# Folding the router and label-adapter weights: the router product computed in transposed tiles, and the per-label sum moved to the vector engine

A Trainium2 kernel in raw Bass, reviewed for correctness before it was run.

## The reference

~~~python
import numpy as np
import jax
import jax.numpy as jnp
def _softmax(x, axis=-1):
    return jax.nn.softmax(x, axis=axis)
def _gelu(x):
    return jax.nn.gelu(x, approximate=True)
def _silu(x):
    return jax.nn.silu(x)
def _sigmoid(x):
    return jax.nn.sigmoid(x)
def _layernorm(x, axis=-1, eps=1e-05):
    m = jnp.mean(x, axis=axis, keepdims=True)
    v = jnp.var(x, axis=axis, keepdims=True)
    return (x - m) / jnp.sqrt(v + eps)
def _scatter_add(tgt, idx, src, axis=0):
    return tgt.at[idx].add(src)
def _segment_sum(src, seg, n):
    return jax.ops.segment_sum(src, seg, n)
kernel_name = 'mk_adaln_attn_ffn_d1_seqx_r8_f1234f'
def setup_inputs(seed: int=0):
    np.random.seed(seed)
    _w = jnp.asarray
    def _rec_inputs():
        import jax
        import jax.numpy as jnp
        _rk = jax.random.key(seed)
        x = -0.000125 + 0.9999 * jax.random.normal(jax.random.fold_in(_rk, 1), (32, 32, 512), jnp.float32)
        _lenS = 32 - jax.random.randint(jax.random.fold_in(_rk, 7), (32,), 0, max(1, 32 // 4) + 1, jnp.int32)
        _lenS2 = 32 - jax.random.randint(jax.random.fold_in(_rk, 8), (32,), 0, max(1, 32 // 4) + 1, jnp.int32)
        itok_B_0_23 = jax.random.randint(jax.random.fold_in(_rk, 11), (32,), 0, 24, jnp.int32)
        itok_B_0_2 = jax.random.randint(jax.random.fold_in(_rk, 12), (32,), 0, 3, jnp.int32)
        return (x, itok_B_0_23, itok_B_0_2)
    x, itok_B_0_23, itok_B_0_2 = _rec_inputs()
    def _L0_cond_setup():
        import jax, jax.numpy as jnp
        import numpy as np
        R = 16
        ALPHA = 32
        SCALING = ALPHA / R
        SLOTS = 32
        IN_F = 512
        OUT_F = 512
        B, T = (8, 128)
        key = jax.random.key(seed)
        k1, k2, k3, k4, k5, k6 = jax.random.split(key, 6)
        x = jax.random.normal(k1, (B, T, IN_F), dtype=jnp.float32)
        adapter_mapping = jax.random.randint(k2, (B,), 0, SLOTS, dtype=jnp.int32)
        W = jax.random.normal(k3, (OUT_F, IN_F), dtype=jnp.float32) * 0.02
        b = jax.random.normal(k4, (OUT_F,), dtype=jnp.float32) * 0.02
        lora_As = jax.random.normal(k5, (SLOTS, IN_F, R), dtype=jnp.float32) * 0.02
        lora_Bs = jax.random.normal(k6, (SLOTS, R, OUT_F), dtype=jnp.float32) * 0.02
        return {'x': x, 'adapter_mapping': adapter_mapping, 'W': W, 'b': b, 'lora_As': lora_As, 'lora_Bs': lora_Bs}
    _L0_cond_all = _L0_cond_setup()
    _L0_cond_in = {k: v for k, v in _L0_cond_all.items() if k in ('W', 'b', 'lora_As', 'lora_Bs')}
    del _L0_cond_all
    def _L0_attn_setup():
        import jax, jax.numpy as jnp
        import numpy as np
        D_IN = 512
        D_OUT = 512
        HEADS = 32
        KV_GROUPS = 8
        HEAD_DIM = D_OUT // HEADS
        GROUP_SIZE = HEADS // KV_GROUPS
        CONTEXT_LEN = 512
        ROPE_BASE = 10000.0
        BATCH, TOKENS = (1, 256)
        def _rope_tables(context_length, head_dim, theta_base):
            inv_freq = 1.0 / theta_base ** (np.arange(0, head_dim, 2)[:head_dim // 2].astype(np.float32) / head_dim)
            pos = np.arange(context_length, dtype=np.float32)
            angles = pos[:, None] * inv_freq[None, :]
            angles = np.concatenate([angles, angles], axis=1)
            return (jnp.asarray(np.cos(angles), jnp.float32), jnp.asarray(np.sin(angles), jnp.float32))
        def _apply_rope(x, cos, sin):
            hd = x.shape[-1]
            x1, x2 = (x[..., :hd // 2], x[..., hd // 2:])
            rotated = jnp.concatenate([-x2, x1], axis=-1)
            return x * cos + rotated * sin
        key = jax.random.key(seed)
        kx, kq, kk, kv, ko = jax.random.split(key, 5)
        s = 0.02
        x = jax.random.normal(kx, (BATCH, TOKENS, D_IN), jnp.float32)
        Wq = jax.random.normal(kq, (D_IN, D_OUT), jnp.float32) * s
        Wk = jax.random.normal(kk, (D_IN, KV_GROUPS * HEAD_DIM), jnp.float32) * s
        Wv = jax.random.normal(kv, (D_IN, KV_GROUPS * HEAD_DIM), jnp.float32) * s
        Wo = jax.random.normal(ko, (D_OUT, D_OUT), jnp.float32) * s
        cos, sin = _rope_tables(CONTEXT_LEN, HEAD_DIM, ROPE_BASE)
        return {'x': x, 'Wq': Wq, 'Wk': Wk, 'Wv': Wv, 'Wo': Wo, 'cos': cos, 'sin': sin}
    _L0_attn_all = _L0_attn_setup()
    _L0_attn_in = {k: v for k, v in _L0_attn_all.items() if k in ('Wq', 'Wk', 'Wv', 'Wo', 'cos', 'sin')}
    del _L0_attn_all
    def _L0_cond2_setup():
        import jax, jax.numpy as jnp
        import numpy as np
        B, S, D_IN, D_OUT = (4, 256, 512, 512)
        R, NUM_LABELERS = (32, 5)
        LORA_SCALING = 16 / 32
        key = jax.random.key(seed)
        k1, k2, k3, k4, k5 = jax.random.split(key, 5)
        x = jax.random.normal(k1, (B, S, D_IN), dtype=jnp.float32)
        labeler_index = jax.random.randint(k2, (B,), 0, NUM_LABELERS, dtype=jnp.int64)
        W = jax.random.normal(k3, (D_OUT, D_IN), dtype=jnp.float32) * 0.02
        lora_A = jax.random.normal(k4, (NUM_LABELERS, D_IN, R), dtype=jnp.float32) * 0.02
        lora_B_w = jax.random.normal(k5, (D_OUT, R), dtype=jnp.float32) * 0.02
        return {'x': x, 'labeler_index': labeler_index, 'W': W, 'lora_A': lora_A, 'lora_B_w': lora_B_w}
    _L0_cond2_all = _L0_cond2_setup()
    _L0_cond2_in = {k: v for k, v in _L0_cond2_all.items() if k in ('W', 'lora_A', 'lora_B_w')}
    del _L0_cond2_all
    def _L0_ffn_setup():
        import jax, jax.numpy as jnp
        import numpy as np
        LORA_SCALE = 16.0 / jnp.sqrt(16.0)
        TOP_K = 2
        key = jax.random.key(seed)
        k1, k2, k3, k4 = jax.random.split(key, 4)
        B_, S, D, O, E, R = (4, 256, 512, 512, 4, 16)
        x = jax.random.normal(k1, (B_, S, D), dtype=jnp.float32)
        router_w = jax.random.normal(k2, (E, D), dtype=jnp.float32) * 0.02
        A = jax.random.normal(k3, (E, R, D), dtype=jnp.float32) * 0.02
        B = jax.random.normal(k4, (O,), dtype=jnp.float32)
        B = jax.random.normal(k4, (E, O, R), dtype=jnp.float32) * 0.02
        return {'x': x, 'router_w': router_w, 'A': A, 'B': B}
    _L0_ffn_all = _L0_ffn_setup()
    _L0_ffn_in = {k: v for k, v in _L0_ffn_all.items() if k in ('router_w', 'A', 'B')}
    del _L0_ffn_all
    return {'x': x, 'itok_B_0_23': itok_B_0_23, 'itok_B_0_2': itok_B_0_2, 'L0_cond_W': _L0_cond_in['W'], 'L0_cond_b': _L0_cond_in['b'], 'L0_cond_lora_As': _L0_cond_in['lora_As'], 'L0_cond_lora_Bs': _L0_cond_in['lora_Bs'], 'L0_attn_Wq': _L0_attn_in['Wq'], 'L0_attn_Wk': _L0_attn_in['Wk'], 'L0_attn_Wv': _L0_attn_in['Wv'], 'L0_attn_Wo': _L0_attn_in['Wo'], 'L0_attn_cos': _L0_attn_in['cos'], 'L0_attn_sin': _L0_attn_in['sin'], 'L0_cond2_W': _L0_cond2_in['W'], 'L0_cond2_lora_A': _L0_cond2_in['lora_A'], 'L0_cond2_lora_B_w': _L0_cond2_in['lora_B_w'], 'L0_ffn_router_w': _L0_ffn_in['router_w'], 'L0_ffn_A': _L0_ffn_in['A'], 'L0_ffn_B': _L0_ffn_in['B']}
def reference(x, itok_B_0_23, itok_B_0_2, L0_cond_W, L0_cond_b, L0_cond_lora_As, L0_cond_lora_Bs, L0_attn_Wq, L0_attn_Wk, L0_attn_Wv, L0_attn_Wo, L0_attn_cos, L0_attn_sin, L0_cond2_W, L0_cond2_lora_A, L0_cond2_lora_B_w, L0_ffn_router_w, L0_ffn_A, L0_ffn_B):
    import jax
    import jax.numpy as jnp
    def _L0_cond_ref(x, adapter_mapping, W, b, lora_As, lora_Bs):
        import jax, jax.numpy as jnp
        import numpy as np
        R = 16
        ALPHA = 32
        SCALING = ALPHA / R
        SLOTS = 32
        IN_F = 512
        OUT_F = 512
        B, T = (8, 128)
        base_out = jnp.einsum('bti,oi->bto', x, W) + b
        A = lora_As[adapter_mapping]
        Bm = lora_Bs[adapter_mapping]
        lora_h = jnp.einsum('bti,bir->btr', x, A)
        lora_out = jnp.einsum('btr,bro->bto', lora_h, Bm)
        return base_out + lora_out * SCALING
    def _L0_attn_ref(x, Wq, Wk, Wv, Wo, cos, sin):
        import jax, jax.numpy as jnp
        import numpy as np
        D_IN = 512
        D_OUT = 512
        HEADS = 32
        KV_GROUPS = 8
        HEAD_DIM = D_OUT // HEADS
        GROUP_SIZE = HEADS // KV_GROUPS
        CONTEXT_LEN = 512
        ROPE_BASE = 10000.0
        BATCH, TOKENS = (1, 256)
        def _rope_tables(context_length, head_dim, theta_base):
            inv_freq = 1.0 / theta_base ** (np.arange(0, head_dim, 2)[:head_dim // 2].astype(np.float32) / head_dim)
            pos = np.arange(context_length, dtype=np.float32)
            angles = pos[:, None] * inv_freq[None, :]
            angles = np.concatenate([angles, angles], axis=1)
            return (jnp.asarray(np.cos(angles), jnp.float32), jnp.asarray(np.sin(angles), jnp.float32))
        def _apply_rope(x, cos, sin):
            hd = x.shape[-1]
            x1, x2 = (x[..., :hd // 2], x[..., hd // 2:])
            rotated = jnp.concatenate([-x2, x1], axis=-1)
            return x * cos + rotated * sin
        B, T, _ = x.shape
        q = (x @ Wq).reshape(B, T, HEADS, HEAD_DIM).transpose(0, 2, 1, 3)
        k = (x @ Wk).reshape(B, T, KV_GROUPS, HEAD_DIM).transpose(0, 2, 1, 3)
        v = (x @ Wv).reshape(B, T, KV_GROUPS, HEAD_DIM).transpose(0, 2, 1, 3)
        cos_t, sin_t = (cos[:T], sin[:T])
        q = _apply_rope(q, cos_t, sin_t)
        k = _apply_rope(k, cos_t, sin_t)
        qg = q.reshape(B, KV_GROUPS, GROUP_SIZE, T, HEAD_DIM)
        scores = jnp.einsum('bgptd,bgsd->bgpts', qg, k)
        causal = jnp.triu(jnp.ones((T, T), bool), k=1)
        scores = jnp.where(causal, -jnp.inf, scores)
        weights = jax.nn.softmax(scores / jnp.sqrt(jnp.float32(HEAD_DIM)), axis=-1)
        ctx = jnp.einsum('bgpts,bgsd->bgptd', weights, v)
        ctx = ctx.reshape(B, HEADS, T, HEAD_DIM).transpose(0, 2, 1, 3).reshape(B, T, D_OUT)
        return ctx @ Wo
    def _L0_cond2_ref(x, labeler_index, W, lora_A, lora_B_w):
        import jax, jax.numpy as jnp
        import numpy as np
        B, S, D_IN, D_OUT = (4, 256, 512, 512)
        R, NUM_LABELERS = (32, 5)
        LORA_SCALING = 16 / 32
        base = jnp.einsum('bsi,oi->bso', x, W)
        labelers_A = lora_A[labeler_index]
        low = jnp.einsum('bsi,bir->bsr', x, labelers_A)
        delta = jnp.einsum('bsr,or->bso', low, lora_B_w) * LORA_SCALING
        return base + delta
    def _L0_ffn_ref(x, router_w, A, B):
        import jax, jax.numpy as jnp
        import numpy as np
        LORA_SCALE = 16.0 / jnp.sqrt(16.0)
        TOP_K = 2
        D = x.shape[-1]
        flat = x.reshape(-1, D)
        logits = flat @ router_w.T
        topk_vals, topk_idx = jax.lax.top_k(logits, TOP_K)
        sparse = jnp.full_like(logits, -jnp.inf)
        rows = jnp.arange(logits.shape[0])[:, None]
        sparse = sparse.at[rows, topk_idx].set(topk_vals)
        gates = jax.nn.softmax(sparse, axis=-1)
        mid = jnp.einsum('tf,erf->ter', flat, A)
        all_deltas = jnp.einsum('ter,eor->teo', mid, B) * LORA_SCALE
        delta = jnp.einsum('te,teo->to', gates, all_deltas)
        return delta.reshape(*x.shape[:-1], -1)
    x = x + _L0_attn_ref(_L0_cond_ref(x, itok_B_0_23, L0_cond_W, L0_cond_b, L0_cond_lora_As, L0_cond_lora_Bs), L0_attn_Wq, L0_attn_Wk, L0_attn_Wv, L0_attn_Wo, L0_attn_cos, L0_attn_sin)
    x = x + _L0_ffn_ref(_L0_cond2_ref(x, itok_B_0_2, L0_cond2_W, L0_cond2_lora_A, L0_cond2_lora_B_w), L0_ffn_router_w, L0_ffn_A, L0_ffn_B)
    return x
_drawn_inputs = setup_inputs
def setup_inputs(seed=0):
    import zlib
    import numpy as np
    out = dict(_drawn_inputs(seed))
    spreads = {}
    factors = {'L0_cond_b': 8.0,
     'L0_cond_lora_As': 8.0,
     'L0_cond_lora_Bs': 8.0,
     'L0_attn_Wq': 8.0,
     'L0_attn_Wk': 8.0,
     'L0_attn_cos': 8.0,
     'L0_attn_sin': 8.0,
     'L0_cond2_lora_A': 7.624,
     'L0_cond2_lora_B_w': 7.707}
    for name, (base, spread) in spreads.items():
        noise = np.random.default_rng([zlib.crc32(name.encode()), seed]).standard_normal(out[name].shape)
        drawn = base * np.exp(spread * noise) if base else spread * noise
        out[name] = jnp.asarray(drawn.astype(out[name].dtype))
    for name, factor in factors.items():
        out[name] = (out[name] * factor).astype(out[name].dtype)
    return out
~~~

## The kernel before

This version passed the check below.

Parts that the change does not touch are left out, as marked.

~~~python
from contextlib import ExitStack
import numpy as np
import concourse.bass as bass
from concourse import mybir
F32 = mybir.dt.float32
F32R = mybir.dt.float32r
I32 = mybir.dt.int32
ALU = mybir.AluOpType
ACT = mybir.ActivationFunctionType
AX = mybir.AxisListType
P = 128
B, T, D = 32, 32, 512
KT = D // P
G = 4
SEQ = B // G
TOK = SEQ * T
TT = TOK // P
HD, NG, PH = 16, 8, 4
R1, R2 = 16, 32
SLOTS, LABELS = 32, 5
E, R = 4, 16
EW = E * R + E
PAIRS = SEQ // 2
NEG = -3.0e38
STEPS = 9
POOL_SLOTS, ACT_SLOTS = 3, 2
C_ID, C_SEL, C_CAUSAL, C_KG, C_SLOT, C_LABEL, C_TRI, C_SIGN, C_N = 0, 128, 384, 416, 420, 428, 432, 464, 465
M_CS, M_BIAS, M_SMALL = 0, 2 * T, 2 * T + KT
M_N = M_SMALL + C_N - C_CAUSAL
# ... lines 30 to 49 left out
def program(nc, xt, xn, idt, wt, wq, wkv, wo, w2, mix_in, small_in, lA, lB, consts, out):
    ctx = ExitStack()
    with ctx:
        def sb(name, shape, dt=F32):
            return ctx.enter_context(nc.sbuf_tensor(name, shape, dt))
        def sem(name):
            return ctx.enter_context(nc.semaphore(name))
        K = sb("K", [P, C_CAUSAL])
        mix = sb("mixed", [P, M_N])
        ids = sb("ids", [1, 2, B], I32)
        Wn = sb("Wn", [P, KT, D])
        W2 = Wn
        WT = [sb(f"WT{i}", [P, KT, D], F32R) for i in "hl"]
        Wqn = sb("Wqn", [P, KT, D])
# ... lines 64 to 67 left out
        BT = [sb("BTh", [P, D], F32R),
              sb("BTl", [P, D], F32R)]
        RL = sb("RL", [P, LABELS, KT, EW])
        RS = sb("RS", [P, SEQ, KT, EW])
# ... lines 72 to 76 left out
        yS = [sb(f"yT{i}", [P, KT, TOK], F32R) for i in "hl"]
        qx = sb("qx", [P, PH, TOK])
        kx = sb("kx", [P, TOK])
        kv = sb("kv", [P, 2, TOK])
        qkc = sb("qkc", [P, PH + 1, TOK])
        qks = sb("qks", [P, PH + 1, TOK])
        sin2 = sb("sin2", [P, T])
        qr = sb("qr", [P, SEQ, PH, T])
        kr = sb("kr", [P, TOK])
        Kbd = sb("Kbd", [P, SEQ, NG // 2, T])
        Vbd = sb("Vbd", [P, SEQ, 2, 2 * HD])
        sm = sb("sm", [P, 2, 2 * NG, T])
        C4 = sm[:].rearrange("p i a b -> p (i a b)")[:, 0:4 * EW].rearrange("p (l n) -> p l n", l=4)
        mx = sb("mx", [P, PAIRS, 2 * NG])
        ex = sb("ex", [P, PAIRS, 2 * NG, T])
        su = sb("su", [P, PAIRS, 2 * NG])
        ri = sb("ri", [P, PAIRS, 2 * NG])
        PT = sb("PT", [P, 2, 4, P])
        RTT = PT[0:EW].rearrange("p i s n -> p (i s n)")[:, 0:D]
        cT = [sb(f"cT{i}", [P, PH, SEQ, T], F32R) for i in "hl"]
        xres = sb("xres", [P, TT, D])
        x1 = sb("x1", [P, 2, TT, D])
        xG = [x1[:, i].rearrange("p t (k n) -> p (t k) n", k=2) for i in range(2)]
        early = x1[:].rearrange("p a t d -> p (a t d)")
        RAT = early[:, W_RAT:W_BW].rearrange("p (c n) -> p c n", c=KT)
        Bw4 = early[:, W_BW:W_A2T].rearrange("p (c m) -> p c m", c=KT)
        A2T = early[:, W_A2T:W_BT].rearrange("p (i k m) -> p i k m", i=2, k=KT)
        Btn = RS[:].rearrange("p s k n -> p (s k n)")[:, 0:D]
        x1T = sb("x1T", [P, TT, KT, P])
        Wkvn = x1T[:].rearrange("p t (k n) m -> p (t k) n m", n=2)
        still = sb("still", [P, P])
        mid = sb("mid", [P, TT, EW])
        m1 = sb("m1", [P, TT])
        lm = sb("lm", [P, TT, E])
        above = sb("above", [P, TT, E, 2, E])
        rk = sb("rk", [P, TT, E])
        le = sb("le", [P, TT, E])
        gw = sb("gw", [P, TT, E])
        gs = sb("gs", [P, TT])
        gr = sb("gr", [P, TT])
        mg = sb("mg", [P, TT, 2, E * R])
        mgT = sb("mgT", [P, TT, P], F32R)
        bank = [ctx.enter_context(nc.psum_tensor(f"bank{i}", [P, 512], F32)) for i in range(8)]
        FR, SMALL, SC, YB, ZB, XB = bank[0:2], bank[2], bank[3:5], bank[5], bank[6], bank[7]
        d_ids, d_K, d_mix, d_kv, d_o, d_w2, d_small, d_bt, d_xres, d_rs, d_slot_pool, d_slot_act = map(
            sem, "d_ids d_K d_mix d_kv d_o d_w2 d_small d_bt d_xres d_rs d_slot_pool d_slot_act".split())
        d_W = [sem(f"d_W{k}") for k in range(KT)]
        d_q = [sem(f"d_q{k}") for k in range(2)]
        d_x = [[sem(f"d_x{i}{h}") for h in range(2)] for i in range(3)]
        d_out = [sem(f"d_out{i}") for i in range(2)]
        d_slot = [sem(f"d_slot{i}") for i in range(2)]
        RTT_ps, RTT_sb, C4_ps, C4_sb, RL_ps, RL_sb, BT_h, zeroed, signed, blank = map(
            sem, "RTT_ps RTT_sb C4_ps C4_sb RL_ps RL_sb BT_h zeroed signed blank".split())
        WT_h, WT_l, Wq_h, Wq_l, Wkv_h, Wkv_l, Wo_h, Wo_l, BT_l, xT_h, xT_l, yT_h, yT_l, cT_l = map(
            sem, "WT_h WT_l Wq_h Wq_l Wkv_h Wkv_l Wo_h Wo_l BT_l xT_h xT_l yT_h yT_l cT_l".split())
        h_ps, h_sb, y_half, y_ps, q_ps, q_sb, kv_ps, kv_sb, kx_sb, k_sin, q_sin, k_cos, q_cos = map(
            sem, "h_ps h_sb y_half y_ps q_ps q_sb kv_ps kv_sb kx_sb k_sin q_sin k_cos q_cos".split())
        k_rope, q_rope, kbd_sb, vs_ps, vbd_sb = map(sem, "k_rope q_rope kbd_sb vs_ps vbd_sb".split())
        sc_ps, masked, maxed, shifted, exped, summed, recip, normed, pt_ps, pt_sb, ctx_ps, ctx_sb = map(
            sem, "sc_ps masked maxed shifted exped summed recip normed pt_ps pt_sb ctx_ps ctx_sb".split())
        wo_ps, x1_sb, x1T_ps, x1T_sb, mid_ps, mid_sb = map(
            sem, "wo_ps x1_sb x1T_ps x1T_sb mid_ps mid_sb".split())
        g_step, g_exp, g_mid, mgT_ps, mgT_h, mgT_l, dl_ps, fin_sb = map(
            sem, "g_step g_exp g_mid mgT_ps mgT_h mgT_l dl_ps fin_sb".split())
        ident = K[:, C_ID:C_ID + P]
        COS, SIN = mix[:, M_CS:M_CS + T], mix[:, M_CS + T:M_CS + 2 * T]
        bias = mix[:, M_BIAS:M_BIAS + KT]
        def small(col, n):
            return mix[:, M_SMALL + col - C_CAUSAL:M_SMALL + col - C_CAUSAL + n]
        def flat(ap):
            return ap.rearrange("p a b -> p (a b)")
        def load_slots(eng, g, seqs, arrived):
# ... lines 149 to 156 left out
        def _(sp):
# ... lines 158 to 165 left out
            def load_labels(g):
                if g:
                    sp.wait_ge(mid_ps, TT * g)
                else:
                    sp.wait_ge(RL_sb, KT)
                    sp.wait_ge(BT_l, 1)
                for s in range(SEQ):
                    label = sp.value_load(ids[0:1, 1, g * SEQ + s:g * SEQ + s + 1], min_val=0, max_val=LABELS - 1)
                    sp.dma_start(RS[:, s].rearrange("p k n -> p (k n)"),
                                 RL[:, bass.ds(label, 1)].rearrange("p a k n -> p (a k n)")).then_inc(d_rs, 16)
            def load_xres():
                for t in range(TT):
# ... lines 178 to 189 left out
            def load_constants():
                sp.dma_start(K[:], consts[:, 0:C_CAUSAL]).then_inc(d_K, 16)
            def load_mix():
                sp.dma_start(mix[:], mix_in).then_inc(d_mix, 16)
# ... lines 194 to 198 left out
            def load_w2():
                sp.wait_ge(WT_l, KT)
                sp.dma_start(W2[:], w2).then_inc(d_w2, 16)
            def load_small():
                sp.dma_start(early[:, 0:W_BT], small_in[:, 0:W_BT]).then_inc(d_small, 16)
# ... lines 204 to 245 left out
        def _(act):
            def load_w(k):
                act.dma_start(Wn[:, k], wt[k]).then_inc(d_W[k], 16)
            def load_wq(i):
                act.dma_start(Wqn[:, 2 * i:2 * i + 2], wq[:, 2 * i:2 * i + 2]).then_inc(d_q[i], 16)
            def first_slot(i):
                act.wait_ge(d_ids, 16)
                load_slots(act, 0, [POOL_SLOTS + i], d_slot_act)
            def copy(dst, src):
                return nc.scalar.copy(dst, src)
            def load_exp():
                act.wait_ge(zeroed, 1)
                nc.scalar.activation(gs[:], gr[:], ACT.Exp)
            def x_high(g, h):
                act.wait_ge(d_x[g % 3][h], 16 * (g // 3 + 1))
                if g:
                    act.wait_ge(y_ps, 2 * g)
                copy(flat(xT[0][:, 2 * h:2 * h + 2]), flat(xF[g % 3][:, 2 * h:2 * h + 2])).then_inc(xT_h, 1)
            def w_high(k):
                act.wait_ge(d_W[k], 16)
                copy(WT[0][:, k], Wn[:, k]).then_inc(WT_h, 1)
            def wq_high(c):
                act.wait_ge(d_q[c // 2], 16)
                copy(flat(Wq[0][:, c]), Wqn[:, c]).then_inc(Wq_h, 1)
            def wkv_high(i):
                act.wait_ge(d_kv, 16)
                copy(Wkv[0][:, 2 * i:2 * i + 2], Wkvn[:, 2 * i:2 * i + 2]).then_inc(Wkv_h, 1)
            def wo_high(h):
                act.wait_ge(d_o, 16)
                copy(Wo[0][:, h], Won[:, h]).then_inc(Wo_h, 1)
            def y_high(g, h):
                if g == 0:
                    act.wait_ge(d_mix, 16)
                act.wait_ge(y_ps, 2 * g + h + 1)
                for c in (2 * h, 2 * h + 1):
                    nc.scalar.activation(yS[0][:, c, :], FR[h][:, (c % 2) * TOK:(c % 2 + 1) * TOK], ACT.Identity,
                                         bias=bias[:, c:c + 1]).then_inc(yT_h, 1)
            def swap(dst, src):
                for r in range(0, P, 32):
                    i = copy(dst[r:r + 32], src[r ^ 32:(r ^ 32) + 32])
                return i
            def q_swap(g, h):
                act.wait_ge(q_ps, 2 * g + h + 1)
                swap(flat(qx[:, 2 * h:2 * h + 2]), FR[h][:]).then_inc(q_sb, 1)
            def kv_copy(g):
                act.wait_ge(kv_ps, g + 1)
                copy(flat(kv[:]), SMALL[:]).then_inc(kv_sb, 1)
            def k_swap(g):
                swap(kx[:], SMALL[:, 0:TOK]).then_inc(kx_sb, 1)
            def v_copy(g):
                act.wait_ge(vs_ps, g + 1)
                copy(Vbd[:].rearrange("p s h n -> p (s h n)"), SMALL[:]).then_inc(vbd_sb, 1)
            def rtt_copy():
                act.wait_ge(RTT_ps, 1)
                copy(RTT, YB[0:EW]).then_inc(RTT_sb, 1)
            def b_high():
                act.wait_ge(d_bt, 16)
                nc.scalar.mul(BT[0][:], Btn, 4.0).then_inc(BT_h, 1)
            def rl_copy(k, src):
                act.wait_ge(RL_ps, k + 1)
                copy(RL[:, :, k], src[:, 0:LABELS * EW].rearrange("p (l n) -> p l n", l=LABELS)).then_inc(RL_sb, 1)
            def exp(g, j):
                act.wait_ge(shifted, PAIRS * g + j + 1)
                nc.scalar.activation(flat(ex[:, j]), flat(sm[:, j % 2]), ACT.Exp, scale=HD ** -0.5).then_inc(exped, 1)
            def pt_copy(g, j, src):
                act.wait_ge(pt_ps, PAIRS * g + j + 1)
                copy(flat(PT[:, j % 2]), src[:]).then_inc(pt_sb, 1)
            def ctx_high(g, r, src):
                act.wait_ge(ctx_ps, 2 * g + r + 1)
                copy(cT[0][:, :, 4 * r:4 * r + 4, :].rearrange("p h s t -> p s h t"),
                     src[:].rearrange("p (s h t) -> p s h t", s=4, h=PH)).then_inc(ctx_sb, 1)
            def x1_cols(src):
                act.wait_ge(x1T_ps, 1)
                copy(flat(x1T[:, 0]), src[:]).then_inc(x1T_sb, 1)
            def last_cols(half, src):
                act.wait_ge(x1T_ps, TT + half)
                copy(flat(x1T[:, 1, 2 * half:2 * half + 2]), src[:, 0:D // 2]).then_inc(x1T_sb, 1)
            def gate_exp(g, ts, n=0):
                act.wait_ge(g_step, STEPS * (g + n) + 4)
                nc.scalar.activation(flat(le[:, ts]), flat(lm[:, ts]), ACT.Exp).then_inc(g_exp, 1)
            def mgT_copy(g, ts, src):
                act.wait_ge(mgT_ps, TT * g + ts.stop)
                copy(mgT[:, ts], src[:, 2 * P:4 * P].rearrange("p (t n) -> p t n", t=TT)[:, ts]).then_inc(mgT_h, ts.stop - ts.start)
            load_w(0)
            load_w(1)
# ... lines 331 to 333 left out
            x_high(0, 0)
            w_high(0)
            first_slot(1)
            w_high(1)
            x_high(0, 1)
            w_high(2)
            load_wq(0)
            w_high(3)
            load_wq(1)
            wq_high(0)
            wq_high(1)
            wq_high(2)
            wq_high(3)
            wkv_high(0)
            wkv_high(1)
            y_high(0, 0)
            y_high(0, 1)
            x_high(1, 0)
            rtt_copy()
            x_high(1, 1)
            q_swap(0, 0)
            q_swap(0, 1)
            kv_copy(0)
            b_high()
            k_swap(0)
            rl_copy(0, ZB)
            wo_high(0)
            wo_high(1)
            rl_copy(1, YB)
            v_copy(0)
            rl_copy(2, XB)
            exp(0, 0)
            wo_high(2)
            y_high(1, 0)
            y_high(1, 1)
            x_high(2, 0)
            x_high(2, 1)
            rl_copy(3, ZB)
            exp(0, 1)
            exp(0, 2)
            kv_copy(1)
            k_swap(1)
            wo_high(3)
            q_swap(1, 0)
            exp(0, 3)
            pt_copy(0, 0, ZB)
            pt_copy(0, 1, YB)
            q_swap(1, 1)
            pt_copy(0, 2, YB)
            ctx_high(0, 0, ZB)
            pt_copy(0, 3, XB)
            exp(1, 0)
            ctx_high(0, 1, ZB)
            v_copy(1)
            y_high(2, 0)
            exp(1, 1)
# ... lines 390 to 446 left out
        def _(pool):
            def norm(g, j):
                pool.wait_ge(recip, PAIRS * g + j + 1)
                nc.gpsimd.tensor_tensor(ex[:, j], ex[:, j],
                                        ri[:, j, :, None].broadcast_to((P, 2 * NG, T)), ALU.mult).then_inc(normed, 1)
            def shift(g, j):
                pool.wait_ge(maxed, PAIRS * g + j + 1)
                nc.gpsimd.tensor_tensor(sm[:, j % 2], sm[:, j % 2], mx[:, j, :, None].broadcast_to((P, 2 * NG, T)),
                                        ALU.subtract).then_inc(shifted, 1)
            def k_times_cos(g):
# ... lines 457 to 459 left out
                nc.gpsimd.tensor_tensor(qkc[:, PH].rearrange("p (s t) -> p s t", t=T), kv[:, 0].rearrange("p (s t) -> p s t", t=T),
                                        COS[:, None, :].broadcast_to((P, SEQ, T)), ALU.mult).then_inc(k_cos, 1)
            def k_times_sin(g):
                if g == 0:
                    pool.wait_ge(signed, 1)
                pool.wait_ge(kx_sb, g + 1)
                nc.gpsimd.tensor_tensor(qks[:, PH].rearrange("p (s t) -> p s t", t=T), kx[:].rearrange("p (s t) -> p s t", t=T),
                                        sin2[:, None, :].broadcast_to((P, SEQ, T)), ALU.mult).then_inc(k_sin, 1)
            def k_sum(g):
                pool.wait_ge(k_sin, g + 1)
                pool.wait_ge(k_cos, g + 1)
                nc.gpsimd.tensor_tensor(kr[:], qkc[:, PH], qks[:, PH], ALU.add).then_inc(k_rope, 1)
            def q_sum(g, h):
                pool.wait_ge(q_sin, 2 * g + h + 1)
                pool.wait_ge(q_cos, 2 * g + h + 1)
                s = slice(2 * h, 2 * h + 2)
                nc.gpsimd.tensor_tensor(qr[:, :, s, :].rearrange("p s h t -> p h s t"),
                                        qkc[:, s].rearrange("p h (s t) -> p h s t", t=T),
                                        qks[:, s].rearrange("p h (s t) -> p h s t", t=T), ALU.add).then_inc(q_rope, 1)
            def k_blocks(g, r):
                pool.wait_ge(k_rope, g + 1)
                nc.gpsimd.tensor_tensor(Kbd[:, 4 * r:4 * r + 4],
                                        kr[:, 4 * T * r:4 * T * (r + 1)].rearrange("p (s t) -> p s t", t=T)[:, :, None].broadcast_to((P, 4, NG // 2, T)),
                                        small(C_KG, NG // 2)[:, None, :, None].broadcast_to((P, 4, NG // 2, T)), ALU.mult).then_inc(kbd_sb, 1)
            def first_slots():
                pool.wait_ge(d_ids, 16)
# ... lines 486 to 548 left out
        def _(dve):
            V = nc.vector
            def x_low(g, h):
                dve.wait_ge(xT_h, 2 * g + h + 1)
                V.tensor_tensor(flat(xT[1][:, 2 * h:2 * h + 2]), flat(xF[g % 3][:, 2 * h:2 * h + 2]),
                                flat(xT[0][:, 2 * h:2 * h + 2].bitcast(F32)), ALU.subtract).then_inc(xT_l, 1)
            def w_low(k):
                dve.wait_ge(WT_h, k + 1)
                V.tensor_tensor(WT[1][:, k], Wn[:, k], WT[0][:, k].bitcast(F32), ALU.subtract).then_inc(WT_l, 1)
            def y_low(g, h):
                dve.wait_ge(yT_h, KT * g + 2 * h + 2)
                for c in (2 * h, 2 * h + 1):
                    V.scalar_tensor_tensor(out=yS[1][:, c], in0=FR[h][:, (c % 2) * TOK:(c % 2 + 1) * TOK], scalar=bias[:, c:c + 1],
                                           in1=yS[0][:, c].bitcast(F32), op0=ALU.add, op1=ALU.subtract).then_inc(yT_l, 1)
            def wq_low(c):
                dve.wait_ge(Wq_h, c + 1)
                V.tensor_tensor(flat(Wq[1][:, c]), Wqn[:, c], flat(Wq[0][:, c].bitcast(F32)), ALU.subtract).then_inc(Wq_l, 1)
            def wkv_low(i):
                dve.wait_ge(Wkv_h, i + 1)
                V.tensor_tensor(Wkv[1][:, 2 * i:2 * i + 2], Wkvn[:, 2 * i:2 * i + 2], Wkv[0][:, 2 * i:2 * i + 2].bitcast(F32),
                                ALU.subtract).then_inc(Wkv_l, 1)
            def wo_low(h):
                dve.wait_ge(Wo_h, h + 1)
                V.tensor_tensor(Wo[1][:, h], Won[:, h], Wo[0][:, h].bitcast(F32), ALU.subtract).then_inc(Wo_l, 1)
            def sine_sign():
                dve.wait_ge(d_mix, 16)
                V.tensor_tensor(sin2[:], SIN, small(C_SIGN, 1).broadcast_to((P, T)), ALU.mult).then_inc(signed, 1)
            def c4_blocks():
                dve.wait_ge(C4_ps, 1)
                V.tensor_tensor(C4, XB[:, None, 0:EW].broadcast_to((P, 4, EW)),
                                small(C_LABEL, 4)[:, :, None].broadcast_to((P, 4, EW)), ALU.mult).then_inc(C4_sb, 1)
            def b_low():
                dve.wait_ge(BT_h, 1)
                V.scalar_tensor_tensor(out=BT[1][:], in0=Btn, scalar=4.0, in1=BT[0][:].bitcast(F32),
                                       op0=ALU.mult, op1=ALU.subtract).then_inc(BT_l, 1)
            def ctx_low(g, r, src):
                dve.wait_ge(ctx_sb, 2 * g + r + 1)
                V.tensor_tensor(cT[1][:, :, 4 * r:4 * r + 4, :].rearrange("p h s t -> p s h t"),
                                src[:].rearrange("p (s h t) -> p s h t", s=4, h=PH),
                                cT[0][:, :, 4 * r:4 * r + 4, :].bitcast(F32).rearrange("p h s t -> p s h t"),
                                ALU.subtract).then_inc(cT_l, 1)
            def adapter_mask(g):
                if g == 0:
                    dve.wait_ge(d_mix, 16)
                dve.wait_ge(h_ps, g + 1)
                V.tensor_tensor(hT[:].rearrange("p (q e t) -> p q e t", e=2, t=T),
                                SMALL[:, 0:2 * T].rearrange("p (e t) -> p e t", e=2)[:, None].broadcast_to((P, SEQ // 2, 2, T)),
                                small(C_SLOT, SEQ).rearrange("p (q e) -> p q e", e=2)[:, :, :, None].broadcast_to((P, SEQ // 2, 2, T)),
                                ALU.mult).then_inc(h_sb, 1)
            def mask(g, j):
# ... lines 599 to 601 left out
                V.tensor_tensor(sm[:, j % 2], SC[j % 2][:].rearrange("p (a s) -> p a s", s=T),
                                small(C_CAUSAL, T)[:, None].broadcast_to((P, 2 * NG, T)), ALU.add).then_inc(masked, 1)
            def top(g, j):
                dve.wait_ge(masked, PAIRS * g + j + 1)
                V.tensor_reduce(mx[:, j], sm[:, j % 2], AX.X, ALU.max).then_inc(maxed, 1)
            def sums(g, j):
                dve.wait_ge(exped, PAIRS * g + j + 1)
                V.tensor_reduce(su[:, j], ex[:, j], AX.X, ALU.add).then_inc(summed, 1)
                dve.wait_ge(summed, PAIRS * g + j + 1)
                V.reciprocal(ri[:, j], su[:, j]).then_inc(recip, 1)
            def q_cosine(g, h):
# ... lines 613 to 616 left out
                V.tensor_tensor(qkc[:, s].rearrange("p h (s t) -> p (h s) t", t=T), FR[h][:].rearrange("p (a t) -> p a t", t=T),
                                COS[:, None, :].broadcast_to((P, 2 * SEQ, T)), ALU.mult).then_inc(q_cos, 1)
            def q_sine(g, h):
                s = slice(2 * h, 2 * h + 2)
# ... lines 621 to 623 left out
                else:
                    dve.wait_ge(signed, 1)
                V.tensor_tensor(qks[:, s].rearrange("p h (s t) -> p (h s) t", t=T), qx[:, s].rearrange("p h (s t) -> p (h s) t", t=T),
                                sin2[:, None, :].broadcast_to((P, 2 * SEQ, T)), ALU.mult).then_inc(q_sin, 1)
            def residual(g, t, src):
                dve.wait_ge(wo_ps, TT * g + t + 1)
                if g >= 2:
                    dve.wait_ge(d_out[g % 2], 16 * TT * (g // 2))
                if g < G - 1:
                    V.tensor_tensor(x1[:, g % 2, t], src[:], flat(xF[g % 3][:, 2 * t:2 * t + 2]), ALU.add).then_inc(x1_sb, 1)
                else:
                    dve.wait_ge(d_xres, 16 * TT)
                    V.tensor_tensor(x1[:, g % 2, t], src[:], xres[:, t], ALU.add).then_inc(x1_sb, 1)
            def last_residual(half, src):
                dve.wait_ge(wo_ps, TT * G + half)
                cols = slice(D // 2 * half, D // 2 * (half + 1))
                V.tensor_tensor(x1[:, 1, 1, cols], src[:, 0:D // 2], xres[:, 1, cols], ALU.add).then_inc(x1_sb, 1)
            def gate_step(ins):
                ins.then_inc(g_step, 1)
            def gate_rank(g, ts, src, n=0):
                nt = ts.stop - ts.start
                dve.wait_ge(mid_ps, TT * g + ts.stop)
                V.tensor_copy(mid[:, ts], src[:, 0:2 * P].rearrange("p (t n) -> p t n", t=TT)[:, ts, 0:EW]).then_inc(mid_sb, 1)
                dve.wait_ge(mid_sb, g + n + 1)
                lg = mid[:, ts, E * R:EW]
# ... lines 649 to 657 left out
                dve.wait_ge(g_step, STEPS * (g + n) + 5)
                gate_step(V.tensor_reduce(rk[:, ts], above[:, ts].rearrange("p t e c j -> p t e (c j)"), AX.X, ALU.add))
            def gate_weigh(g, ts, n=0):
                dve.wait_ge(g_step, STEPS * (g + n) + 6)
# ... lines 662 to 664 left out
                dve.wait_ge(g_step, STEPS * (g + n) + 7)
                gate_step(V.tensor_reduce(gs[:, ts], gw[:, ts], AX.X, ALU.add))
                dve.wait_ge(g_step, STEPS * (g + n) + 8)
                gate_step(V.reciprocal(gr[:, ts], gs[:, ts]))
            def gate_rows(g, t, n=0):
                dve.wait_ge(g_step, STEPS * (g + n) + 9)
                for i in range(2):
                    V.scalar_tensor_tensor(out=mg[:, t, i].rearrange("p (e r) -> p e r", e=E),
                                           in0=mid[:, t, 0:E * R].rearrange("p (e r) -> p e r", e=E), scalar=gr[:, t:t + 1],
                                           in1=gw[:, t, :, None].broadcast_to((P, E, R)), op0=ALU.mult,
                                           op1=ALU.mult).then_inc(g_mid, 1)
            def mgT_low(g, ts, src):
# ... lines 677 to 679 left out
            def finish(g, t, src):
                dve.wait_ge(dl_ps, TT * g + t + 1)
                V.tensor_tensor(x1[:, g % 2, t], src[:], x1[:, g % 2, t], ALU.add).then_inc(fin_sb, 1)
            V.memset(still[:], 0.0).then_inc(blank, 1)
            V.memset(gr[:], 0.0).then_inc(zeroed, 1)
            x_low(0, 0)
            w_low(0)
# ... lines 687 to 689 left out
            w_low(3)
            sine_sign()
            adapter_mask(0)
            wq_low(0)
            wq_low(1)
            wq_low(2)
            wq_low(3)
            wkv_low(0)
            wkv_low(1)
            y_low(0, 0)
            y_low(0, 1)
            c4_blocks()
            x_low(1, 0)
            q_cosine(0, 0)
            x_low(1, 1)
            q_sine(0, 0)
            q_sine(0, 1)
            q_cosine(0, 1)
            mask(0, 0)
            top(0, 0)
            b_low()
            adapter_mask(1)
            sums(0, 0)
            mask(0, 1)
            top(0, 1)
            y_low(1, 0)
            y_low(1, 1)
            mask(0, 2)
            top(0, 2)
            sums(0, 1)
            x_low(2, 0)
            sums(0, 2)
            mask(0, 3)
            x_low(2, 1)
            top(0, 3)
            q_cosine(1, 0)
            q_sine(1, 0)
# ... lines 727 to 834 left out
        def _(pe):
            def mm(dst, lhsT, rhs, start, stop):
                return nc.tensor.matmul(dst, lhsT, rhs, start=start, stop=stop)
            def mm3(dst, lhsT, rhs, start, stop):
# ... lines 839 to 841 left out
            def keep_clock(n, dst):
                pe.wait_ge(blank, 1)
                for _ in range(n):
                    mm(dst[:, 0:P], still[:], still[:], True, True)
            def tr(dst, src, n=P):
                return nc.tensor.transpose(dst, src, ident[0:n, 0:n])
            def adapter_in(g):
# ... lines 849 to 861 left out
                i.then_inc(h_ps, 1)
            def y_product(c, k, u, r, first=False):
                nc.tensor.matmul(FR[c // 2][:, (c % 2) * TOK:(c % 2 + 1) * TOK], WT[u][:, k, P * c:P * (c + 1)], xT[r][:, k],
                                 start=first, stop=False, skip_group_check=True)
# ... lines 866 to 884 left out
            def y_adapter(g, h):
# ... lines 886 to 889 left out
                for n in range(2):
                    for e in ((1, 0) if h else (0, 1)):
                        rows, b = slice(P // 2 * e, P // 2 * (e + 1)), e ^ h
                        i = nc.tensor.matmul(FR[b][:, n * TOK + P * e:n * TOK + P * (e + 1)],
                                             B1[g % 2][rows, P * (2 * b + n):P * (2 * b + n + 1)], hT[rows, P * e:P * (e + 1)],
                                             start=False, stop=True, skip_group_check=True)
                        if h and n:
                            i.then_inc(y_ps, 1)
# ... lines 898 to 907 left out
                    i.then_inc(q_ps, 1)
            def kv_tile(g, n):
                if g == 0:
                    pe.wait_ge(Wkv_l, 2)
                pe.wait_ge(yT_l, KT * (g + 1))
                for c in range(KT):
                    i = mm3(SMALL[:, TOK * n:TOK * (n + 1)], [w[:, c, n] for w in Wkv], [z[:, c] for z in yS], c == 0, c == KT - 1)
                if n:
                    i.then_inc(kv_ps, 1)
            def v_spread(g):
                if g == 0:
                    pe.wait_ge(d_K, 16)
                pe.wait_ge(kx_sb, g + 1)
                for s in range(SEQ):
                    for a in range(4):
                        i = mm(SMALL[T * a:T * (a + 1), 64 * s:64 * (s + 1)], kv[:, 1, T * s:T * (s + 1)],
                               K[:, C_SEL + 64 * a:C_SEL + 64 * (a + 1)], True, True)
                i.then_inc(vs_ps, 1)
            def fold_router():
                pe.wait_ge(d_small, 16)
                pe.wait_ge(d_w2, 16)
                for c in range(KT):
                    i = mm(YB[0:EW], RAT[:, c], W2[:, c], c == 0, c == KT - 1)
                i.then_inc(RTT_ps, 1)
            def fold_label_b():
                for c in range(KT):
                    i = mm(XB[:, 0:EW], Bw4[:, c], RAT[:, c], c == 0, c == KT - 1)
                i.then_inc(C4_ps, 1)
            def fold_labels(k, dst):
                pe.wait_ge(RTT_sb, 1)
                pe.wait_ge(C4_sb, 1)
                pe.wait_ge(d_K, 16)
                if k == 3:
                    pe.wait_ge(RL_sb, 1)
                mm(dst[:, 0:LABELS * EW], RTT[:, P * k:P * (k + 1)], ident[0:EW, None, 0:EW].broadcast_to((EW, LABELS, EW)), True, False)
                mm(dst[:, 0:4 * EW], A2T[:, 0, k], C4.rearrange("p l n -> p (l n)"), False, False)
                mm(dst[:, 4 * EW:LABELS * EW], A2T[:, 1, k], C4[:, 3], False, True).then_inc(RL_ps, 1)
            def scores(g, r):
                pe.wait_ge(q_rope, 2 * g + 2)
                if g or r:
                    pe.wait_ge(masked, PAIRS * g + 2 * r)
                pe.wait_ge(kbd_sb, 2 * g + r + 1)
                for s in range(4):
                    for i in range(2):
                        rows = slice(P // 2 * i, P // 2 * (i + 1))
                        m = mm(SC[i][:, P * s:P * (s + 1)], qr[rows, 4 * r + s].rearrange("p h t -> p (h t)"),
                               Kbd[rows, 4 * r + s].rearrange("p g t -> p (g t)"), True, True)
                        if s == 3:
                            m.then_inc(sc_ps, 1)
            def p_transposes(g, j, dst):
                if g == 0 and j < 2:
                    pe.wait_ge(RL_sb, KT)
                if 0 < g < G - 1 and j >= 2:
                    pe.wait_ge(fin_sb, TT * g)
                pe.wait_ge(normed, PAIRS * g + j + 1)
                for s in range(4):
                    i = tr(dst[:, P * s:P * (s + 1)], flat(ex[:, j])[:, P * s:P * (s + 1)])
                i.then_inc(pt_ps, 1)
            def context(g, r, dst):
# ... lines 967 to 970 left out
                for s in range(4):
                    for q in range(NG // 2):
                        half, rows = q // 2, slice(2 * T * (q % 2), 2 * T * (q % 2 + 1))
                        i = mm(dst[2 * HD * q:2 * HD * (q + 1), P * s:P * (s + 1)], Vbd[rows, 4 * r + s, half],
                               PT[rows, half, s], True, True)
                i.then_inc(ctx_ps, 1)
            def project(g, o, dst):
# ... lines 978 to 1009 left out
            def mid_logits(g, t, dst):
# ... lines 1011 to 1015 left out
                for k in range(KT):
                    for s in range(4):
                        cols = xG[g % 2][:, k, P * t + T * s:P * t + T * (s + 1)] if g < G - 1 else x1T[:, t, k, T * s:T * (s + 1)]
                        i = mm(dst[T * s:T * (s + 1), P * t:P * t + EW], cols, RS[:, 4 * t + s, k], k == 0, k == KT - 1)
                i.then_inc(mid_ps, 1)
            def mid_transpose(g, t, dst):
                pe.wait_ge(g_mid, 2 * (TT * g + t + 1))
                tr(dst[:, P * (TT + t):P * (TT + t + 1)], flat(mg[:, t])).then_inc(mgT_ps, 1)
            def delta(g, half, dst):
                pe.wait_ge(mgT_l, TT * (g + 1))
                if g == 0:
                    pe.wait_ge(BT_l, 1)
                for k in range(2):
                    for u in range(2):
                        i = mm(dst[:, TOK * k:TOK * (k + 1)], BT[u][:, P * (2 * half + k):P * (2 * half + k + 1)],
                               flat(mgT[:]), u == 0, u == 1)
                i.then_inc(dl_ps, 1)
            def delta_rows(t, dst):
                pe.wait_ge(mgT_l, TT * (G - 1) + t + 1)
                mm(dst[:], mgT[:, t], BT[0][:], True, False)
                mm(dst[:], mgT[:, t], BT[1][:], False, True).then_inc(dl_ps, 1)
            keep_clock(10, ZB)
            y_first(0)
            y_first(1)
            y_first_low(0)
            y_first(2)
            y_first_low(1)
            y_first(3)
            y_first_low(2)
            y_first_low(3)
            adapter_in(0)
            y_adapter(0, 0)
            y_adapter(0, 1)
            keep_clock(6, ZB)
            q_tile(0, 2)
            q_tile(0, 0)
            q_tile(0, 1)
            q_tile(0, 3)
            kv_tile(0, 0)
            kv_tile(0, 1)
            fold_router()
            fold_label_b()
            y_base(1, 0)
            fold_labels(0, ZB)
            fold_labels(1, YB)
            fold_labels(2, XB)
            fold_labels(3, ZB)
            v_spread(0)
            scores(0, 0)
            adapter_in(1)
            y_base(1, 2)
            y_base(1, 1)
            y_base(1, 3)
            y_adapter(1, 0)
            y_adapter(1, 1)
            scores(0, 1)
            kv_tile(1, 0)
            kv_tile(1, 1)
            q_tile(1, 0)
# ... lines 1075 to 1180 left out
def kernel(**inputs):
# ... lines 1182 to 1189 left out
    bw4 = np.tile(tiles(bw), (1, 1, 4)).reshape(P, -1)
    a2t = np.concatenate([a2[i:i + 4].transpose(0, 2, 1).reshape(4 * R2, D) for i in range(2)], 1)
    bt = np.tile(fB.transpose(0, 2, 1).reshape(E * R, D), (2, 1))
# ... lines 1193 to 1211 left out
    for name, v in laid:
        arrays[name] = np.ascontiguousarray(v)
        args.append(nc.dram_tensor(name, arrays[name].shape, mybir.dt.from_np(arrays[name].dtype), kind="ExternalInput").ap())
    args.append(nc.dram_tensor("out", (G, P, KT * TOK), F32, kind="ExternalOutput").ap())
# ... lines 1216 to 1222 left out
~~~

## The change

The fold of the router matrix through the second conditioning weight now yields its result with the feature dimension already on partitions, one 128-row tile per `fold_router(k)`. The identity matmul that transposed `RTT` inside `fold_labels` therefore disappears. The scalar engine copies the four tiles once into `W2R`. The vector engine's `label_sum` adds each tile to the label part while evacuating PSUM into `RL`, which removes four copies from the scalar queue.

~~~diff
--- before.py
+++ after.py
@@ -91,9 +91,9 @@
         ex = sb("ex", [P, PAIRS, 2 * NG, T])
         su = sb("su", [P, PAIRS, 2 * NG])
         ri = sb("ri", [P, PAIRS, 2 * NG])
         PT = sb("PT", [P, 2, 4, P])
-        RTT = PT[0:EW].rearrange("p i s n -> p (i s n)")[:, 0:D]
+        W2R = PT[:].rearrange("p i s n -> p (i s n)")[:, 0:KT * EW].rearrange("p (k n) -> p k n", k=KT)
         cT = [sb(f"cT{i}", [P, PH, SEQ, T], F32R) for i in "hl"]
         xres = sb("xres", [P, TT, D])
         x1 = sb("x1", [P, 2, TT, D])
         xG = [x1[:, i].rearrange("p t (k n) -> p (t k) n", k=2) for i in range(2)]
@@ -124,10 +124,10 @@
         d_q = [sem(f"d_q{k}") for k in range(2)]
         d_x = [[sem(f"d_x{i}{h}") for h in range(2)] for i in range(3)]
         d_out = [sem(f"d_out{i}") for i in range(2)]
         d_slot = [sem(f"d_slot{i}") for i in range(2)]
-        RTT_ps, RTT_sb, C4_ps, C4_sb, RL_ps, RL_sb, BT_h, zeroed, signed, blank = map(
-            sem, "RTT_ps RTT_sb C4_ps C4_sb RL_ps RL_sb BT_h zeroed signed blank".split())
+        W2R_ps, W2R_sb, C4_ps, C4_sb, RL_ps, RL_sb, BT_h, zeroed, signed, blank = map(
+            sem, "W2R_ps W2R_sb C4_ps C4_sb RL_ps RL_sb BT_h zeroed signed blank".split())
         WT_h, WT_l, Wq_h, Wq_l, Wkv_h, Wkv_l, Wo_h, Wo_l, BT_l, xT_h, xT_l, yT_h, yT_l, cT_l = map(
             sem, "WT_h WT_l Wq_h Wq_l Wkv_h Wkv_l Wo_h Wo_l BT_l xT_h xT_l yT_h yT_l cT_l".split())
         h_ps, h_sb, y_half, y_ps, q_ps, q_sb, kv_ps, kv_sb, kx_sb, k_sin, q_sin, k_cos, q_cos = map(
             sem, "h_ps h_sb y_half y_ps q_ps q_sb kv_ps kv_sb kx_sb k_sin q_sin k_cos q_cos".split())
@@ -294,17 +294,14 @@
                 swap(kx[:], SMALL[:, 0:TOK]).then_inc(kx_sb, 1)
             def v_copy(g):
                 act.wait_ge(vs_ps, g + 1)
                 copy(Vbd[:].rearrange("p s h n -> p (s h n)"), SMALL[:]).then_inc(vbd_sb, 1)
-            def rtt_copy():
-                act.wait_ge(RTT_ps, 1)
-                copy(RTT, YB[0:EW]).then_inc(RTT_sb, 1)
+            def w2r_copy():
+                act.wait_ge(W2R_ps, 1)
+                copy(flat(W2R), YB[:, 0:KT * EW]).then_inc(W2R_sb, 1)
             def b_high():
                 act.wait_ge(d_bt, 16)
                 nc.scalar.mul(BT[0][:], Btn, 4.0).then_inc(BT_h, 1)
-            def rl_copy(k, src):
-                act.wait_ge(RL_ps, k + 1)
-                copy(RL[:, :, k], src[:, 0:LABELS * EW].rearrange("p (l n) -> p l n", l=LABELS)).then_inc(RL_sb, 1)
             def exp(g, j):
                 act.wait_ge(shifted, PAIRS * g + j + 1)
                 nc.scalar.activation(flat(ex[:, j]), flat(sm[:, j % 2]), ACT.Exp, scale=HD ** -0.5).then_inc(exped, 1)
             def pt_copy(g, j, src):
@@ -348,28 +345,24 @@
             wkv_high(1)
             y_high(0, 0)
             y_high(0, 1)
             x_high(1, 0)
-            rtt_copy()
+            w2r_copy()
             x_high(1, 1)
             q_swap(0, 0)
             q_swap(0, 1)
             kv_copy(0)
             b_high()
             k_swap(0)
-            rl_copy(0, ZB)
             wo_high(0)
             wo_high(1)
-            rl_copy(1, YB)
             v_copy(0)
-            rl_copy(2, XB)
             exp(0, 0)
             wo_high(2)
             y_high(1, 0)
             y_high(1, 1)
             x_high(2, 0)
             x_high(2, 1)
-            rl_copy(3, ZB)
             exp(0, 1)
             exp(0, 2)
             kv_copy(1)
             k_swap(1)
@@ -576,8 +569,13 @@
             def c4_blocks():
                 dve.wait_ge(C4_ps, 1)
                 V.tensor_tensor(C4, XB[:, None, 0:EW].broadcast_to((P, 4, EW)),
                                 small(C_LABEL, 4)[:, :, None].broadcast_to((P, 4, EW)), ALU.mult).then_inc(C4_sb, 1)
+            def label_sum(k, src):
+                dve.wait_ge(W2R_sb, 1)
+                dve.wait_ge(RL_ps, k + 1)
+                V.tensor_tensor(RL[:, :, k], src[:, 0:LABELS * EW].rearrange("p (l n) -> p l n", l=LABELS),
+                                W2R[:, k, None].broadcast_to((P, LABELS, EW)), ALU.add).then_inc(RL_sb, 1)
             def b_low():
                 dve.wait_ge(BT_h, 1)
                 V.scalar_tensor_tensor(out=BT[1][:], in0=Btn, scalar=4.0, in1=BT[0][:].bitcast(F32),
                                        op0=ALU.mult, op1=ALU.subtract).then_inc(BT_l, 1)
@@ -704,8 +702,12 @@
             x_low(1, 1)
             q_sine(0, 0)
             q_sine(0, 1)
             q_cosine(0, 1)
+            label_sum(0, ZB)
+            label_sum(1, YB)
+            label_sum(2, XB)
+            label_sum(3, ZB)
             mask(0, 0)
             top(0, 0)
             b_low()
             adapter_mask(1)
@@ -922,27 +924,27 @@
                     for a in range(4):
                         i = mm(SMALL[T * a:T * (a + 1), 64 * s:64 * (s + 1)], kv[:, 1, T * s:T * (s + 1)],
                                K[:, C_SEL + 64 * a:C_SEL + 64 * (a + 1)], True, True)
                 i.then_inc(vs_ps, 1)
-            def fold_router():
+            def fold_router(k):
                 pe.wait_ge(d_small, 16)
                 pe.wait_ge(d_w2, 16)
                 for c in range(KT):
-                    i = mm(YB[0:EW], RAT[:, c], W2[:, c], c == 0, c == KT - 1)
-                i.then_inc(RTT_ps, 1)
+                    i = mm(YB[:, EW * k:EW * (k + 1)], W2[:, c, P * k:P * (k + 1)], RAT[:, c], c == 0, c == KT - 1)
+                if k == KT - 1:
+                    i.then_inc(W2R_ps, 1)
             def fold_label_b():
                 for c in range(KT):
                     i = mm(XB[:, 0:EW], Bw4[:, c], RAT[:, c], c == 0, c == KT - 1)
                 i.then_inc(C4_ps, 1)
             def fold_labels(k, dst):
-                pe.wait_ge(RTT_sb, 1)
                 pe.wait_ge(C4_sb, 1)
-                pe.wait_ge(d_K, 16)
+                if k == 1:
+                    pe.wait_ge(W2R_sb, 1)
                 if k == 3:
                     pe.wait_ge(RL_sb, 1)
-                mm(dst[:, 0:LABELS * EW], RTT[:, P * k:P * (k + 1)], ident[0:EW, None, 0:EW].broadcast_to((EW, LABELS, EW)), True, False)
-                mm(dst[:, 0:4 * EW], A2T[:, 0, k], C4.rearrange("p l n -> p (l n)"), False, False)
-                mm(dst[:, 4 * EW:LABELS * EW], A2T[:, 1, k], C4[:, 3], False, True).then_inc(RL_ps, 1)
+                mm(dst[:, 0:4 * EW], A2T[:, 0, k], C4.rearrange("p l n -> p (l n)"), True, True)
+                mm(dst[:, 4 * EW:LABELS * EW], A2T[:, 1, k], C4[:, 3], True, True).then_inc(RL_ps, 1)
             def scores(g, r):
                 pe.wait_ge(q_rope, 2 * g + 2)
                 if g or r:
                     pe.wait_ge(masked, PAIRS * g + 2 * r)
@@ -1052,9 +1054,12 @@
             q_tile(0, 1)
             q_tile(0, 3)
             kv_tile(0, 0)
             kv_tile(0, 1)
-            fold_router()
+            fold_router(0)
+            fold_router(1)
+            fold_router(2)
+            fold_router(3)
             fold_label_b()
             y_base(1, 0)
             fold_labels(0, ZB)
             fold_labels(1, YB)
~~~

## The check

The check is the build for the chip, then a run in the instruction-level simulator with its race detector on. The run must end, and the outputs must be finite and agree with the reference within bounds. The ways it can end:

A. it passes
B. a data race: two accesses to the same memory (SBUF, PSUM or DRAM) that nothing orders, a PSUM bank conflict among them
C. a semaphore race: a wait that different increments can meet, or an increment or clear that is not ordered with a wait and can change what the wait sees
D. deadlock or hang: instructions wait on each other for ever, whether the build finds the cycle, the simulator stops, or the run times out
E. NaN or inf turns up in an output or on the way
F. wrong values: finite, but they differ from the reference by more than the check allows
G. a read of memory that was never written or still holds another tile's data, or an access out of bounds
H. the build refuses the kernel: no space, an operand or instruction that the hardware rules do not allow, or a check of the builder such as low-precision accumulation
I. the chip stops the program with an error

## The review, before the run

**Algebra.** The old code formed `RTT[n,d] = Σ_o RA[o,n]·W2[o,d]` and transposed slice k through the identity. The new matmul uses `W2[:, c, P * k:P * (k + 1)]` as stationary and `RAT[:, c]` as moving, so it gives slice k of the same sum, already transposed. The label terms keep their operands. The five label columns are 4·68 + 68 = 340, and `label_sum` adds `W2R[:, k, None]` to all five. The result is the same fp32 sum in a slightly different order.

**PSUM groups.**
- `fold_router` opens and closes four groups one after another in YB, columns 0–271.
- `fold_labels` makes two closed groups, columns 0–271 and 272–339.
- The PSUM page of the Trainium skill says a starting matmul clears the bank's written bits but not its data. No group is open when the next one starts, so nothing is lost. `kv_tile` and `delta` already work this way.
- 340 fp32 values fit the 512 of one bank.

**YB.** PE writes the router tiles and `w2r_copy` reads them after `W2R_ps`, which is incremented only at k = 3. PE overwrites YB in `fold_labels(1, YB)` after `if k == 1: pe.wait_ge(W2R_sb, 1)`. Safe.

**XB.** `c4_blocks` reads it, and every `fold_labels` waits on `C4_sb` before k = 2 writes it. Safe.

**ZB.** k = 0 and k = 3 share it. k = 3 waits `RL_sb` ≥ 1, which is the completion of `label_sum(0, ZB)`.

**Later use of these banks.** `p_transposes(0, 0)` and `(0, 1)` wait `RL_sb` ≥ 4. Before that, PE in `scores(0, 1)` waits `masked` ≥ 2, which comes after all four `label_sum` calls in the vector queue. The PE work listed in between touches only SMALL, SC and FR.

**W2R on top of PT.** It covers columns 0–271 of PT's 1024. The vector engine reads it after `W2R_sb`. The first overwrite is `pt_copy(0, 0)`, behind `pt_ps`, behind PE's `RL_sb` ≥ KT, behind `label_sum(3)`. The chain closes even though the reader is now another engine.

**C4 on top of sm.** The last C4 read is PE's `fold_labels(3)`. `mask(0, 0)` consumes the output of `scores(0, 0)`, which PE issues later. Unchanged.

**RL and RS.** One engine increments `RL_sb` four times in order. SP waits for `KT` before the label DMAs, and `BT_l` still protects `Btn` inside RS.

**Deadlock.** This is the place that deserves the least trust, because PE now waits on the vector queue at k = 3.
- `label_sum(0)` sits behind `c4_blocks`, `x_low(1, ·)` and the group 0 `q_cosine` and `q_sine` calls.
- Those need `C4_ps`, `xT_h`, `q_ps` and `q_sb`.
- The PE sources (`fold_label_b`, `q_tile(0, ·)`, `y_adapter(0, ·)`) all precede `fold_labels`.
- - The scalar sources `x_high(1, ·)` and `q_swap(0, ·)` need from PE only `y_ps`, `W2R_ps` and `q_ps`, also produced earlier.
- `label_sum(3)` needs `RL_ps` = 4, for which PE needs only `RL_sb` = 1.
- `mask(0, 0)` comes after `label_sum` in the vector queue, and `scores(0, 0)` comes after `fold_labels(3)` on PE. Both run forward, so there is no cycle.

**Removed waits.** `fold_labels` no longer reads `ident`, so dropping `d_K` there is sound. `v_spread(0)` still waits `d_K` before any transpose. The scalar queue no longer waits on `RL_ps`. Its later work has its own waits: `d_o`, `vs_ps`, `shifted`, `y_ps`.

**Operand rules.** `label_sum` has one PSUM input and one SBUF input, both starting at partition 0, within the PSUM page's limit of one PSUM tensor input on VectorE. The shapes are all (128, 5, 68). Indexing with `None` and an implied trailing dimension already occurs in `k_blocks`. All of `W2R` is written before it is read.

**Numerics.** Only rounding order changes. A top-2 flip would need a near tie in the logits, which is unlikely.

**Residual risk.** An omitted line could still name an old semaphore, or rely on an ordering that the removed scalar copies gave. Nothing shown does.

A 0.89, B 0.03, C 0.01, D 0.02, E 0.005, F 0.02, G 0.01, H 0.01, I 0.005

Forecast: A

## The result

The version passed the check.

## An earlier try

An earlier version of this change deadlocked:

~~~text
DeadlockException: Deadlock detected!
simulate(): machine quiescent with 13 timeline(s) still parked — deadlock:
  core 0 I-1123: parked on SemWait { wait: SyncWait { sync_type: semaphore, id: 168, ant_name: Some("vs_ps"), wait_mode: sem_ge_imm, wait_value: Some(1), wait_reg: None }, receive_overhead_ns: 8 }
  core 0 I-1125: parked on DeviceAcquire { device: Engine { engine: Activation, component: WAIT_STAGE }, role: OTHER, parts: DeviceParts { mask: 65535, mode: 0 } }
  core 0 I-1127: parked on DeviceAcquire { device: Engine { engine: Activation, component: WAIT_STAGE }, role: OTHER, parts: DeviceParts { mask: 65535, mode: 0 } }
  core 0 I-1129: parked on DeviceAcquire { device: Engine { engine: Activation, component: WAIT_STAGE }, role: OTHER, parts: DeviceParts { mask: 65535, mode: 0 } }
  core 0 I-1130: parked on DeviceAcquire { device: Engine { engine: Activation, component: WAIT_STAGE }, role: OTHER, parts: DeviceParts { mask: 65535, mode: 0 } }
  core 0 I-1132: parked on DeviceAcquire { device: Engine { engine: Activation, component: WAIT_STAGE }, role: OTHER, parts: DeviceParts { mask: 65535, mode: 0 } }
[cut]
~~~

From that version to this one:

~~~diff
--- before.py
+++ after.py
@@ -691,28 +691,28 @@
             wq_low(0)
             wq_low(1)
             wq_low(2)
             wq_low(3)
             wkv_low(0)
             wkv_low(1)
             y_low(0, 0)
             y_low(0, 1)
             c4_blocks()
-            label_sum(0, ZB)
-            label_sum(1, YB)
-            label_sum(2, XB)
-            label_sum(3, ZB)
             x_low(1, 0)
             q_cosine(0, 0)
             x_low(1, 1)
             q_sine(0, 0)
             q_sine(0, 1)
             q_cosine(0, 1)
+            label_sum(0, ZB)
+            label_sum(1, YB)
+            label_sum(2, XB)
+            label_sum(3, ZB)
             mask(0, 0)
             top(0, 0)
             b_low()
             adapter_mask(1)
             sums(0, 0)
             mask(0, 1)
             top(0, 1)
             y_low(1, 0)
             y_low(1, 1)
~~~

## Why

**Vector queue position.** The earlier try decides this. Its diff to the passing version moves only the four `label_sum` calls.
- Vector order in the earlier try: `c4_blocks()`, `label_sum(0, ZB)` to `label_sum(3, ZB)`, then `x_low(1, 0)`, `q_cosine(0, 0)`, `x_low(1, 1)` and the rest.
- PE order in both: the four `fold_router` calls, `fold_label_b()`, `y_base(1, 0)`, `fold_labels(0, ZB)` to `fold_labels(3, ZB)`, `v_spread(0)`.
- Scalar order in both: `w2r_copy()` comes well before `v_copy(0)`.

The tool shows a wait on `vs_ps` for value 1. Among the lines printed, only `act.wait_ge(vs_ps, g + 1)` with g = 0 has that value, so the scalar queue stood at `v_copy(0)`. The other activation entries printed wait for its wait stage. It was therefore past `w2r_copy()` and `k_swap(0)`, and `W2R_ps` had fired. `vs_ps` comes from `v_spread(0)`, which sits behind `fold_labels(3, ZB)` on PE.

The cycle follows by elimination. `label_sum(0, ZB)` needs `dve.wait_ge(RL_ps, k + 1)`, and PE first raises `RL_ps` in `fold_labels(0, ZB)`. Had PE got through that call, `label_sum(0, ZB)` would have run and met the `RL_sb` wait of k = 3. `C4_sb` comes from `c4_blocks()`, ahead of `label_sum` on the vector queue. That leaves `y_base(1, 0)`, ahead of `fold_labels(0, ZB)` on PE. As `y_product` indicates, it needs group 1's input and an FR bank, and the vector calls that supply them, such as `x_low(1, 0)` and `q_cosine(0, 0)`, stood behind `label_sum`. PE waited for vector work that was itself waiting for PE.

The passing order puts all of these calls ahead of `label_sum(0, ZB)`, so PE can reach the fold.

**Banks.** YB's router tiles are read by `copy(flat(W2R), YB[:, 0:KT * EW])` before k = 1 overwrites them, because of `if k == 1:` and `pe.wait_ge(W2R_sb, 1)`. Without it, no printed line would keep PE from writing the bank under the scalar read, though a wait in the omitted body of `y_base(1, 0)` might (not run). ZB is reused at k = 3 after `pe.wait_ge(RL_sb, 1)`, which `label_sum(0, ZB)` raises first. XB is free because every `fold_labels` call waits on `C4_sb`.

**PSUM start flags.** The identity matmul that opened the old group is gone, so both remaining matmuls became `True, True`. Leaving `False` on them would add to earlier data wherever the written bit is set. For k = 1 the last start in YB, that of `fold_router(3)`, leaves the bits set on columns 204 to 271 alone, so the router tile of k = 3 would be added into label 3's columns (not run).

**Shared SBUF.** `W2R` covers 272 of PT's 1024 columns. `pt_copy(0, 0, ZB)` overwrites them only after `pt_ps`, which PE raises behind `pe.wait_ge(RL_sb, KT)`. By then all four vector reads are done. The move of the last reader from PE to the vector engine keeps this order because `RL_sb` is now raised by that reader.

**Values.** Each `fold_router(k)` computes rows 128k to 128k + 127 of the same sum that the old code transposed. `label_sum` adds it to all five label columns, 340 in total, the width of the two matmuls together.

**Not settled.** The PE and vector lines of the deadlock are cut, and the body of `y_base` is among the lines left out, so which wait closed the cycle is inferred. The pass does not show how close any gate ranking comes to a tie, nor whether the change saves time.

## On a chip

No run on a chip is shown, so real engine timing and fp32 matmul rounding on silicon stay open. The PSUM page of the Trainium skill says that the chip does not stall on a bank collision but raises an error while the run goes on to its end; by the code, the banks in the changed region are ordered by semaphores rather than by timing.

## The review in hindsight

The forecast was right, and the deadlock section was the right place to distrust. The step it rested on was listing what stands ahead of `label_sum(0)` in the vector queue and checking that each item can finish without the fold. The YB, ZB and PT chains were also traced to the correct lines.

There is one real gap. The review says the PE sources "all precede `fold_labels`", which covers what the vector queue needs from PE. It never asks what PE needs before it reaches `fold_labels(0, ZB)`. The printed PE list has `y_base(1, 0)` between `fold_label_b()` and that call, and it belongs to group 1, whose low part comes from `x_low(1, ·)`. The review mentions `x_low(1, ·)` only as a delay ahead of `label_sum`, not as something PE may depend on.

That is the side on which the earlier try failed. The same argument applied to the earlier order would have found `c4_blocks` ahead of `label_sum` and nothing wrong. The body of `y_base` is left out, so its exact wait could not be quoted, but the call order was there to be placed against the vector list.

## What to carry to other kernels

When a PSUM evacuation moves to another engine's in-order queue, check both directions: what the new reader waits behind, and what the producing engine must get from that same queue before it reaches the producing instruction. Write the two call lists side by side; here, placing the same four calls before or after the six vector calls from `x_low(1, 0)` to `q_cosine(0, 1)` decided between a deadlock and a pass. The engine named in a deadlock message may only be downstream of the cycle, as the scalar engine parked on `vs_ps` was here.
